# A change to a kernel

A Trainium2 kernel in raw Bass. Each change is traced through the code before it is run; then its result is given, and at the end why.

## The inputs

From the reference program:

~~~python
kernel_name = 'mk_cond_resid_d4_seqx_r4_e90b1c'
~~~

The reference program's inputs, by name, type and shape:

~~~text
x: float32 [128, 64, 1024]
itok_B_8_3872: int32 [128]
itok_B_0_15: int32 [128]
itok_B_6_15: int32 [128]
itok_B_0_2: int32 [128]
L0_cond_log_dt: float32 [64]
L0_cond_C: float32 [64, 64, 2]
L0_cond_log_A_real: float32 [64, 64]
L0_cond_A_imag: float32 [64, 64]
L0_cond_D: float32 [64]
L1_cond_weights: float32 [16, 64, 64]
L2_cond_base_weight: float32 [1024, 1024]
L2_cond_base_bias: float32 [1024]
L2_cond_lora_A_w: float32 [32, 16, 1024]
L2_cond_lora_B_w: float32 [32, 1024, 16]
L3_cond_W: float32 [1024, 1024]
L3_cond_lora_A: float32 [5, 1024, 32]
L3_cond_lora_B_w: float32 [1024, 32]
~~~

## The kernel

This version passes the check below. Parts that the changes do not touch are left out, as marked.

~~~python
import math
import concourse.bass as bass
from concourse import mybir
F32, F32R = mybir.dt.float32, mybir.dt.float32r
I32, U8 = mybir.dt.int32, mybir.dt.uint8
ALU = mybir.AluOpType
ACT = mybir.ActivationFunctionType
B, C, T = 128, 64, 1024
N = 64
P = 128
K8 = T // P
S1 = 16
A2N, R2 = 32, 16
L3N, R3 = 5, 32
AR, LR = A2N * R2, L3N * R3
G = 32
HB = T // 2
TILES = B // 2
KR = 2 * R2 + 2 * R3
KS = 2 * R2 + R3
KC = 2 * R2 + 2
ROUND = 1.5 * 2.0 ** 23
TWO_PI = 6.283184
LOG2E = 1.4426950408889634
LN2_HI, LN2_LO = 0.693145751953125, 1.4286068203094172e-06
WT = T + KR
GW = 3 * P
GROUPS_OF = ((0, GW), (GW, 2 * GW), (2 * GW, WT))
TAIL = T - 2 * GW
QT = T // 4
TOEP = 3 * QT
TFOLD = 3 * QT - P
RAW0 = TOEP + TFOLD - T
LAYOUT_END = 229368
def program(nc, x, steps, cond, adapter, labeler, log_dt, ssm_c, log_a_real, a_imag, ssm_d,
            mix_w, w2, bias2, lora2_a, lora2_b, w3, lora3_a, lora3_b, out):
    base = (nc.sbuf_base + 63) // 64 * 64
    def at(name, shape, dtype, offset):
        size = math.prod(shape[1:]) * mybir.dt.size(dtype)
        assert base + offset + size <= LAYOUT_END, (name, base + offset + size)
        return nc.alloc_sbuf_tensor_at(name, shape, dtype, offset=base + offset), (offset + size + 31) // 32 * 32
# ... lines 42 to 47 left out
    b3t, o = at("b3t", [P, T], F32, o)
    B3_ROWS = slice(2 * R2, KS)
# ... lines 50 to 58 left out
    kern, _ = at("kern", [G, C, G], F32, o_fac_t)
    ramp, _ = at("ramp", [P, T], F32, o_fac_t)
    assert o <= o_lora2
    waste, _ = at("waste", [P, T], F32, o_lora2 + 4 * K8 * AR)
# ... lines 63 to 76 left out
    dcol, o = at("dcol", [G, C], F32, o)
    bias_col, o = at("bias_col", [P, K8], F32, o)
    bias_p3, o = at("bias_p3", [P, K8], F32, o)
    lora_a_raw, o = at("lora_a_raw", [P, AR // P, T], F32, o_phase)
    b2_out, o = at("b2_out", [P, 2, T], F32R, o)
    c_out = []
    for i in range(AR // P + 1):
        t, o = at(f"c_out{i}", [P, LR], F32, o)
        c_out.append(t)
    hmask, o = at("hmask", [P, 2 * R2], F32, o)
    hm, o = at("hm", [KS, P], F32, o)
    hc, hs, hrow = [], [], []
    for name, two, shape, dtype in (("hrow", hrow, [P, P], F32), ("hc", hc, [KC, P], F32), ("hs", hs, [2 * KS, 2, P], F32R)):
        for i in range(2):
            t, o = at(f"{name}{i}", shape, dtype, o)
            two.append(t)
    assert o <= o_p3
    stack, o_stacks = [], o_phase
    for i in range(2):
        t, o_stacks = at(f"stack{i}", [2 * KS, 2, T], F32R, o_stacks)
        stack.append(t)
    bias_parts, _ = at("bias_parts", [1, 2, T], F32R, o_stacks)
    o = o_dense1
    def nat(name, cols, dtype=F32, parts=C):
        nonlocal o
        t, o = at(name, [parts, cols], dtype, o)
        return t
    logs, exps = nat("logs", N + 1), nat("exps", N + 1)
    e_k, e_f, e_q, e_2k = (nat(f"e_{n}", N + 1) for n in "kfqs")
    e_i = nat("e_i", N + 1, I32)
    aim, cri = nat("aim", N), nat("cri", 2 * N)
    decay, angle, em1, turns, frac, sin1, sinh, cosm1, zr, zi, den, nr, ni, tmp, tmp2 = (
        nat(f"n_{n}", N) for n in range(15))
    par = nat("par", 4 * 2 * N)
# ... lines 111 to 116 left out
    xt0, _ = at("xt0", [P, T], F32, o_st + 4 * T)
# ... lines 118 to 120 left out
    for name, to, count, shape, dtype in (
            ("ut", ut, 2, [P, 2, K8, P], F32R),
            ("dt", dt, 2, [P, 2, 2, P], F32R),
            ("utf", utf, 2, [P, 3, P], F32),
            ("toep", toep, 2, [P, 2, TOEP + TFOLD], F32R),
            ("tri", tri, 2, [P, P], F32),
# ... lines 127 to 133 left out
    o = o_p3
    def pair(name, shape, dtype=F32):
        nonlocal o
        two = []
        for i in range(2):
            t, o = at(f"{name}{i}", shape, dtype, o)
            two.append(t)
        return two
    x1_in = pair("x1_in", [P, T])
    x2f = pair("x2f", [P, K8, P])
    x2t = pair("x2t", [P, 2, K8, P], F32R)
    y_out = pair("y_out", [P, T])
    a_gath = pair("a_gath", [P, K8, KR])
    m_gath = pair("m_gath", [P, P])
    c_gath = pair("c_gath", [KC, KR])
    ps = [nc.alloc_psum_tensor(f"ps{i}", [P, T], F32) for i in range(4)]
    kern_d = nc.dram_tensor("kern_d", [C, T + P], F32).ap()
    x1_d = nc.dram_tensor("x1_d", [B, C, T], F32).ap()
    b2_d = nc.dram_tensor("b2_d", [A2N, R2, 2, T], F32).ap()
    c_d = nc.dram_tensor("c_d", [AR + 1, LR], F32).ap()
    def f(ap):
        return ap.bitcast(F32)
    J_W3 = 0
    J_PAR = J_W3 + K8 + 1
    J_D0 = (J_PAR - 1, J_PAR + 1, J_PAR + 2, J_PAR + 3)
    J_A3 = J_D0[-1] + 1
    J_K = J_A3 + K8
    J_D1 = J_K + 2
    J_C = J_D1 + half_t
    J_ROW = J_C + AR // P + 1
    J_B3 = J_ROW + 1
    J_B2 = J_B3 + 1
    JOBS = J_B2 + AR // P
    LA_PS = (2, 3, 1)
    LA_ACT, LA_VECTOR = (4, 5), (0, 1, 2, 3, 6, 7)
    def bank(j):
        return 1 + j % 3 if j < J_D0[0] else j % 4
    def freed(j):
        return j + 1 if j < J_PAR else j
    SMALL, LATER = 3, 7
    CONSTS = 7 + 12 + 1
    FIXED = 3 + 2 * 4 + 5
    sem = nc.alloc_semaphore
    in_small, in_later, in_bias, in_la, in_b2, in_a3, in_b3, in_mix = (
        sem(f"in_{n}") for n in ("small", "later", "bias", "la", "b2", "a3", "b3", "mix"))
    in_w3 = [sem(f"in_w3_{i}") for i in range(K8)]
    in_w2 = [sem(f"in_w2_{i}") for i in range(K8)]
    consts = sem("consts")
    chain = sem("chain")
    pchain = sem("pchain")
    base_ready = sem("base_ready")
    trig_in, trig_out = sem("trig_in"), sem("trig_out")
    part_ready = sem("part_ready")
    fac_sum, fac_mid = sem("fac_sum"), sem("fac_mid")
    la_done, la_vector, la_scalar = sem("la_done"), sem("la_vector"), sem("la_scalar")
    fac_turns, fac_decay = sem("fac_turns"), sem("fac_decay")
    fac_arg, fac_sin, fac_exp = sem("fac_arg"), sem("fac_sin"), sem("fac_exp")
    factors = sem("factors")
    w3_ready, p2_ready = sem("w3_ready"), sem("p2_ready")
    job_done, job_hi = sem("job_done"), sem("job_hi")
    job_free = sem("job_free")
    staged_hi, staged_lo = sem("staged_hi"), sem("staged_lo")
    kern_ready, kern_stored = sem("kern_ready"), sem("kern_stored")
    fixed = sem("fixed")
    stack_copied = sem("stack_copied")
    bias_ready = sem("bias_ready")
    b2_hi, b2_stored = sem("b2_hi"), sem("b2_stored")
    c_stored = sem("c_stored")
    def ready(eng, semaphore, value):
        if not isinstance(value, int) or value > 0:
            eng.wait_ge(semaphore, value)
    x_in = [sem(f"x_in{i}") for i in range(4)]
    x1_stored = [sem(f"x1_stored{i}") for i in range(4)]
    toep_in = [sem(f"toep_in{i}") for i in range(2)]
    toep_hi, toep_lo = sem("toep_hi"), sem("toep_lo")
    ut_ps, ut_hi, ut_lo = sem("ut_ps"), sem("ut_hi"), sem("ut_lo")
    diff_ready, dt_hi, dt_lo = sem("diff_ready"), sem("dt_hi"), sem("dt_lo")
# ... lines 211 to 215 left out
    GROUPS = C // 4
    def over_channels(eng, body):
        for u in range(4):
            body(0, u)
        with eng.Fori(1, GROUPS) as k:
            for u in range(4):
                body(k, u)
    toep_view = bass.AP(tensor=kern_d.tensor, offset=0, ap=[[T + P, C], [1, P], [1, T]])
    b2_rows = b2_d.rearrange("a r h t -> (a r) h t")
    STAGES = [p2[:, :, i * P:(i + 1) * P] for i in range(K8)] + [b2raw[:, :, i * P:(i + 1) * P] for i in range(AR // P)]
    STAGE_JOBS = list(J_D0) + list(range(J_D1, J_D1 + half_t)) + list(range(J_B2, J_B2 + AR // P))
    with nc.Block() as block:
        @block.sync
        def _(sp):
            for to, of in ((logs[:, 0:N], log_a_real), (logs[:, N:N + 1], log_dt.unsqueeze(1)), (aim[:], a_imag)):
                sp.dma_start(to, of).then_inc(in_small, 16)
            def load_p2(i):
                cols = slice(i * P, (i + 1) * P)
                sp.dma_start(p2[:, :, cols], w2.rearrange("(c p) t -> p c t", p=P)[:, :, cols]).then_inc(in_w2[i], 16)
# ... lines 235 to 241 left out
            for i in range(1, K8):
                load_p2(i)
            sp.dma_start(b3t[:], bias2.unsqueeze(0).to_broadcast([P, T])).then_inc(in_bias, 16)
            for c in range(K8):
                sp.dma_start(a3raw[:, c, :].rearrange("p (l r) -> p l r", r=R3),
                             lora3_a.rearrange("l (c p) r -> c p l r", p=P)[c]).then_inc(in_a3, 16)
            for c in range(K8):
                sp.dma_start(b2raw[:, c, :].rearrange("p (a r) -> p a r", r=R2),
                             lora2_b.rearrange("a (c p) r -> c p a r", p=P)[c]).then_inc(in_b2, 16)
            sp.dma_start(b3_raw[:], lora3_b.rearrange("(c p) r -> p c r", p=P)).then_inc(in_b3, 16)
            sp.wait_ge(kern_ready, 1)
            sp.dma_start(kern_d[:, 0:T].rearrange("h (q r) -> q h r", q=G), kern[:]).then_inc(kern_stored, 16)
            sp.wait_ge(job_done, J_C)
            sp.dma_start(lora_a_raw[:], lora2_a.rearrange("(c a) r t -> (a r) c t", c=AR // P)).then_inc(in_la, 16)
            for m in range(AR // P + 1):
                sp.wait_ge(job_free, freed(J_C + m))
                rows = P if m < AR // P else 1
                sp.dma_start(c_d[m * P:m * P + rows], c_out[m][0:rows]).then_inc(c_stored, 16)
            def load_x(k, u):
                if not isinstance(k, int) or k > 0:
                    sp.wait_ge(x1_stored[u], 16 * k)
                sp.dma_start(xt[u][:], x[:, bass.ds(4 * k + u, 1), :].squeeze(1)).then_inc(x_in[u], 16)
            def load_toep(k, u):
                h = 4 * k + u
                ready(sp, toep_hi, h - 1)
                ready(sp, toep_lo, h - 1)
                ready(sp, dt_lo, h - 1)
                sp.dma_start(toep_raw[u % 2][:, RAW0:], toep_view[bass.ds(h, 1), :, :].squeeze(0)).then_inc(toep_in[u % 2], 16)
            def store_x1(k, u):
                sp.wait_ge(x1_ready, 4 * k + u + 1)
                sp.dma_start(x1_d[:, bass.ds(4 * k + u, 1), :].squeeze(1), xt[u][:]).then_inc(x1_stored[u], 16)
            sp.wait_ge(kern_stored, 32)
            for half in range(2):
                sp.dma_start(mix[C * half:C * half + C], mix_w.rearrange("s c d -> c s d")).then_inc(in_mix, 16)
            sp.wait_ge(job_done, J_B3 + 1)
            load_toep(0, 0)
            for m in range(AR // P):
                if m == AR // P - 2:
                    sp.wait_ge(job_done, JOBS - 1)
                    load_x(0, 0)
                sp.wait_ge(job_free, freed(J_B2 + m))
                sp.dma_start(b2_rows[m * P:(m + 1) * P], f(b2_out[:])).then_inc(b2_stored, 16)
            sp.wait_ge(job_done, JOBS)
            for u in range(1, 3):
                load_x(0, u)
                load_toep(0, u)
            def channel(k, u, loads=True):
                if loads or u < 1:
                    load_toep(k + (u + 3) // 4, (u + 3) % 4)
                    load_x(k + (u + 3) // 4, (u + 3) % 4)
                store_x1(k, u)
            for u in range(4):
                channel(0, u)
            with sp.Fori(1, GROUPS - 1) as k:
                for u in range(4):
                    channel(k, u)
            for u in range(4):
                channel(GROUPS - 1, u, loads=False)
                if u == 2:
                    sp.wait_ge(fixed, FIXED)
                    for to, of in ((stack[1][B3_ROWS], stack[0][B3_ROWS]),
                                   (stack[1][KS + 2 * R2:2 * KS, 0], stack[0][KS + 2 * R2:2 * KS, 0]),
                                   (stack[0][KS:KS + 2, 1], bias_parts[:]), (stack[1][KS:KS + 2, 1], bias_parts[:])):
                        sp.dma_start(f(to), f(of)).then_inc(stack_copied, 16)
            sp.wait_ge(stack_copied, 16 * 4)
            for u in range(4):
                sp.wait_ge(x1_stored[u], 16 * GROUPS)
            sp.wait_ge(b2_stored, 16 * (AR // P))
            sp.wait_ge(c_stored, 16 * (AR // P + 1))
        @block.gpsimd
        def _(pool):
            made = [0]
            def const(ins):
                made[0] += 1
                ins.then_inc(consts, 1)
                pool.wait_ge(consts, made[0])
            const(nc.gpsimd.memset(ident[:], 0.0))
            const(nc.gpsimd.affine_select(ident[:], ident[:], pattern=[[-1, P]], base=0, channel_multiplier=1,
                                          compare_op=ALU.not_equal, fill=1.0))
            const(nc.gpsimd.iota(grid[:, 0, :], pattern=[[-G, G]], base=G * (G - 1), channel_multiplier=0,
                                 allow_small_or_imprecise_dtypes=True))
# ... lines 323 to 336 left out
            def link(ins):
                steps_done[0] += 1
                ins.then_inc(pchain, 1)
                pool.wait_ge(pchain, steps_done[0])
            tt = nc.gpsimd.tensor_tensor
            def stage_low(n):
                pool.wait_ge(staged_hi, n + 1)
                tt(staged[n % 2][:, 1], STAGES[n], f(staged[n % 2][:, 0]), ALU.subtract).then_inc(staged_lo, 1)
            def add_identity(weights, landed, added, i):
                block_of = weights[:, i, i * P:(i + 1) * P]
                pool.wait_ge(landed[i], 16)
                tt(block_of, block_of, ident[:], ALU.add).then_inc(added, 1)
# ... lines 349 to 358 left out
            def across(j):
                return part[:, j, :].unsqueeze(2).to_broadcast([P, C, G])
            def steps_of(j):
                return grid[:, j, :].unsqueeze(1).to_broadcast([P, C, G])
# ... lines 363 to 379 left out
            def toep_low(k, u):
                h = 4 * k + u
                pool.wait_ge(toep_hi, h + 1)
                nc.gpsimd.tensor_tensor(toep[u % 2][:, 1, 0:T], toep_raw[u % 2][:, :RAW0 - 1:-1], f(toep[u % 2][:, 0, 0:T]),
                                        ALU.subtract).then_inc(toep_lo, 1)
            def fold(k, u):
                k, u = k + u // 4, u % 4
                pool.wait_ge(toep_in[u % 2], 32 * k + 16 * (u // 2) + 16)
                raw = toep_raw[u % 2]
                tt(raw[:, 0:RAW0], raw[:, RAW0:2 * RAW0], raw[:, RAW0 + QT:2 * RAW0 + QT], ALU.add).then_inc(fold_begun, 1)
                pool.wait_ge(fold_begun, 4 * k + u + 1)
                tt(raw[:, RAW0:TFOLD], raw[:, 2 * RAW0:RAW0 + TFOLD], raw[:, 2 * RAW0 + QT:RAW0 + TFOLD + QT], ALU.add).then_inc(folded, 1)
            def channel(k, u, ahead=True):
                toep_low(k, u)
                if ahead:
                    fold(k, u + 1)
# ... lines 396 to 409 left out
        def _(act):
            def trig(to, scale, bias):
                nc.scalar.activation(to, to, ACT.Sin, scale=scale, bias=bias).then_inc(fac_sin, 1)
            for to, of in ((cri[:], ssm_c.rearrange("h n c -> h (n c)")), (lens_i[:], steps.unsqueeze(1)),
                           (dcol[:], ssm_d.unsqueeze(0).to_broadcast([G, C])),
                           (bias8[:], bias2.rearrange("(c p) -> c p", p=P)),
                           (index[:, 0:B], cond.unsqueeze(0)), (index[:, B:2 * B], adapter.unsqueeze(0)),
                           (index[:, 2 * B:3 * B], labeler.unsqueeze(0))):
                act.dma_start(to, of).then_inc(in_later, 16)
            def high(j, to, of):
                act.wait_ge(job_done, j + 1)
                nc.scalar.activation(to, of, ACT.Copy).then_inc(job_hi, 1)
            def stage_high(n):
                if n < K8:
                    act.wait_ge(p2_ready, n + 1)
                elif n == K8:
                    act.wait_ge(in_b2, 16 * K8)
                if n >= 2:
                    act.wait_ge(job_done, STAGE_JOBS[n - 2] + 1)
                nc.scalar.activation(staged[n % 2][:, 0], STAGES[n], ACT.Copy).then_inc(staged_hi, 1)
# ... lines 430 to 439 left out
            def dense0_high(i):
                high(J_D0[i], dense0[:, 0, i, 0:T], ps[J_D0[i] % 4][:])
# ... lines 442 to 455 left out
            act.wait_ge(fac_decay, 2)
            nc.scalar.activation(fac_t[:], fac_t[:], ACT.Exp).then_inc(fac_exp, 1)
            act.wait_ge(fac_arg, 3)
            trig(fac_w[:], -TWO_PI, phase[:, 5:6])
            act.wait_ge(kern_stored, 32)
            for i in range(half_t):
                stage_high(half_t + i + 2)
                high(J_D1 + i, dense1[:, 0, i, 0:T], ps[(J_D1 + i) % 4][:])
            for m in range(AR // P):
                act.wait_ge(job_done, J_B2 + m + 1)
                if m >= 1:
                    act.wait_ge(b2_stored, 16 * m)
                nc.scalar.activation(b2_out[:, 0], ps[(J_B2 + m) % 4][:], ACT.Copy).then_inc(b2_hi, 1)
                if m + K8 + 2 < len(STAGES):
                    stage_high(m + K8 + 2)
            def split_high(k, u):
                h = 4 * k + u
                act.wait_ge(folded, h + 1)
                ready(act, conv_done, h - 1)
                nc.scalar.activation(tri[u % 2][:], toep_raw[u % 2][:, :TOEP + TFOLD - P - 1:-1], ACT.Copy).then_inc(tri_ready, 1)
                nc.scalar.activation(toep[u % 2][:, 0], toep_raw[u % 2][:, ::-1], ACT.Copy).then_inc(toep_hi, 1)
                act.wait_ge(ut_ps, h + 1)
                xp = ps[0][:].rearrange("p (i b) -> p i b", i=K8)
                nc.scalar.activation(utf[u % 2][:, 0:2], xp[:, 2:4], ACT.Copy)
                nc.scalar.activation(ut[u % 2][:, 0], xp, ACT.Copy).then_inc(ut_hi, 1)
                nc.scalar.activation(utf[u % 2][:, 2], xp[:, K8 - 1], ACT.Copy).then_inc(utf_ready, 1)
                if isinstance(h, int) and h == 0:
                    for i in LA_ACT:
                        act.wait_ge(la_done, i + 1)
                        nc.scalar.activation(lora2_in[:, i, :], ps[LA_PS[i % 3]][:, 0:AR], ACT.Copy).then_inc(la_scalar, 1)
                act.wait_ge(diff_ready, h + 1)
# ... lines 487 to 490 left out
        def _(dve):
            count = [0]
            def link(ins):
                count[0] += 1
                ins.then_inc(chain, 1)
                dve.wait_ge(chain, count[0])
            tt, ts, stt = nc.vector.tensor_tensor, nc.vector.tensor_scalar, nc.vector.scalar_tensor_tensor
            highs = [0]
            def low(j, to, of, high):
                highs[0] += 1
                dve.wait_ge(job_hi, highs[0])
                tt(to, of, f(high), ALU.subtract).then_inc(job_free, 1)
            def p3_low(i):
                low(J_W3 + i, p3[:, 1, i, :], ps[bank(J_W3 + i)][:], p3[:, 0, i, :])
            def exp_parts(z, k, r, q, two_k, ki):
                link(ts(k, z, LOG2E, ROUND, ALU.mult, ALU.add))
                link(ts(k, k, ROUND, -126.0, ALU.subtract, ALU.max))
                link(ts(k, k, 127.0, None, ALU.min))
                link(stt(r, k, -LN2_HI, z, ALU.mult, ALU.add))
                link(stt(r, k, -LN2_LO, r, ALU.mult, ALU.add))
                link(ts(q, r, 1.0 / 40320, None, ALU.mult))
                for n in (5040, 720, 120, 24, 6, 2, 1):
                    link(stt(q, q, 1.0 / n, r, ALU.add, ALU.mult))
                link(ts(ki, k, 127.0, None, ALU.add))
                link(ts(two_k.bitcast(I32), ki, 23, None, ALU.logical_shift_left))
# ... lines 516 to 524 left out
            dve.wait_ge(chain, count[0])
            tt(frac[:], turns[:], tmp[:], ALU.subtract).then_inc(trig_in, 1)
            p3_low(0)
            p3_low(1)
# ... lines 529 to 559 left out
            def both(j):
                return p4[:, j, :, :]
            def twice(t):
                return t[:].unsqueeze(1).to_broadcast([C, 2, N])
# ... lines 564 to 570 left out
            link(tt(both(3), twice(tmp), twice(tmp2), ALU.add))
            nc.vector.tensor_copy(lens[:], lens_i[:]).then_inc(base_ready, 1)
            dve.wait_ge(base_ready, 1)
            dve.wait_ge(consts, CONSTS)
            link(ts(mask[:], ramp[:], lens[:], None, ALU.is_lt))
            mask_made = count[0]
            def bias_products(first, end):
                for c in range(first, end):
                    link(nc.vector.tensor_tensor_reduce(out=waste[:], in0=w3_raw[:, c, :], in1=b3t[:], scale=1.0, scalar=0.0,
                                                        op0=ALU.mult, op1=ALU.add, accum_out=bias_p3[:, c:c + 1]))
# ... lines 581 to 584 left out
            link(nc.vector.tensor_copy(part[:], ps[J_PAR % 4][:, 0:4 * C].rearrange("p (j h) -> p j h", j=4)))
            nc.vector.tensor_copy(bias_col[:], ps[J_PAR % 4][:, 4 * C:4 * C + K8]).then_inc(part_ready, 1)
            def reduced(to, of, j):
                link(ts(to, of, phase[:, j:j + 1], ROUND, ALU.add, ALU.add))
                stt(to, to, ROUND, of, ALU.subtract, ALU.subtract).then_inc(fac_arg, 1)
            bias_products(2, 5)
            dve.wait_ge(fac_turns, 1)
            reduced(fac_u[:], fac_v[:], 0)
            bias_products(5, K8)
            nc.vector.memset(waste[:, 0:1], 0.0).then_inc(bias_ready, 1)
            def dense0_low(i):
                low(J_D0[i], dense0[:, 1, i, 0:T], ps[J_D0[i] % 4][:], dense0[:, 0, i, 0:T])
# ... lines 597 to 599 left out
            def across(j):
                return part[:, j, :].unsqueeze(2).to_broadcast([P, C, G])
# ... lines 602 to 610 left out
            dense0_low(3)
            def copied(j, to, of, scale=None):
                dve.wait_ge(job_done, j + 1)
                if scale is None:
                    return nc.vector.tensor_copy(to, of)
                return ts(to, of, scale, None, ALU.mult)
            for i in range(K8):
                copied(J_A3 + i, lora3_in[:, i, :], ps[(J_A3 + i) % 4][:, 0:LR]).then_inc(job_free, 1)
                if i == 0:
                    dve.wait_ge(fac_turns, 2)
# ... lines 621 to 625 left out
            for i in range(2):
                j = J_K + i
                dve.wait_ge(job_done, j + 1)
                nc.vector.tensor_copy(kern[:, i * C // 2:(i + 1) * C // 2, :],
                                      ps[j % 4][0:G, :].rearrange("q (h r) -> q h r", r=G)).then_inc(job_free, 1)
            dve.wait_ge(job_free, freed(J_K + 1))
            link(ts(dcol[:], dcol[:], 1.0, last[:], ALU.add, ALU.mult))
            tt(kern[:, :, G - 1], kern[:, :, G - 1], dcol[:], ALU.add).then_inc(kern_ready, 1)
            for i in range(half_t):
                low(J_D1 + i, dense1[:, 1, i, 0:T], ps[(J_D1 + i) % 4][:], dense1[:, 0, i, 0:T])
            for m in range(AR // P + 1):
                rows = P if m < AR // P else 1
                copied(J_C + m, c_out[m][0:rows], ps[(J_C + m) % 4][0:rows, 0:LR]).then_inc(job_free, 1)
            copied(J_ROW, b3t[0:1], ps[J_ROW % 4][0:1, :]).then_inc(job_free, 1)
            copied(J_B3, b3t[B3_ROWS], ps[J_B3 % 4][0:R3, :], 0.5).then_inc(job_free, 1)
            made = [0]
            def fix(ins):
                made[0] += 1
                ins.then_inc(fixed, 1)
                dve.wait_ge(fixed, made[0])
            fix(nc.vector.memset(hmask[:], 0.0))
            for b in range(2):
                fix(nc.vector.memset(hmask[b * C:(b + 1) * C, b * R2:(b + 1) * R2], 1.0))
            for v in range(2):
                fix(nc.vector.memset(hrow[v][:], 0.0))
                for b in range(2):
                    fix(nc.vector.tensor_copy(hc[v][2 * R2:KC, b * C:(b + 1) * C],
                                              ident[2 * R2:KC, 2 * R2 + b:2 * R2 + b + 1].to_broadcast([2, C])))
                fix(nc.vector.memset(f(hs[v][KS:KS + 2, 1]), 1.0))
            for m in range(AR // P):
                dve.wait_ge(b2_hi, m + 1)
                tt(b2_out[:, 1], ps[(J_B2 + m) % 4][:], f(b2_out[:, 0]), ALU.subtract).then_inc(job_free, 1)
            def a2_copied(i):
                dve.wait_ge(la_done, i + 1)
                nc.vector.tensor_copy(lora2_in[:, i, :], ps[LA_PS[i % 3]][:, 0:AR]).then_inc(la_vector, 1)
            def transposed_low(k, u):
                h = 4 * k + u
                dve.wait_ge(utf_ready, h + 1)
                tt(ut[u % 2][:, 1], ps[0][:].rearrange("p (i b) -> p i b", i=K8), f(ut[u % 2][:, 0]),
                   ALU.subtract).then_inc(ut_lo, 1)
                dve.wait_ge(toep_hi, h + 1)
                tt(toep[u % 2][:, 1, T:], toep_raw[u % 2][:, RAW0 - 1::-1], f(toep[u % 2][:, 0, T:]), ALU.subtract)
                ready(dve, dt_lo, h)
                tt(udiff[:], ps[0][:, 0:QT].rearrange("p (i b) -> p i b", i=2), utf[u % 2][:, 0:2], ALU.subtract).then_inc(diff_ready, 1)
                dve.wait_ge(dt_hi, h + 1)
                tt(dt[u % 2][:, 1], udiff[:], f(dt[u % 2][:, 0]), ALU.subtract).then_inc(dt_lo, 1)
            def masked(k, u):
                h = 4 * k + u
                y, shared = ps[2 + u % 2], ps[1][:, (u % 2) * HB:(u % 2) * HB + QT]
                dve.wait_ge(conv_done, h + 1)
                ready(dve, unfold_done, h)
                nc.vector.tensor_copy(shared_in[:], shared).then_inc(shared_out, 1)
                dve.wait_ge(chain, mask_made)
                nc.vector.copy_predicated(xt[u][:, 0:HB], mask[:, 0:HB], y[:, 0:HB])
                dve.wait_ge(shared_out, h + 1)
                tt(y[:, HB:HB + QT], y[:, HB:HB + QT], shared_in[:], ALU.add)
                tt(y[:, HB + QT:T], y[:, HB + QT:T], shared_in[:], ALU.subtract).then_inc(unfold_done, 1)
                dve.wait_ge(unfold_done, h + 1)
                dve.sem_inc(mask_begun, 1)
                nc.vector.copy_predicated(xt[u][:, HB:T], mask[:, HB:T], y[:, HB:T]).then_inc(x1_ready, 1)
            def channel(k, u, ahead=True):
                if ahead:
                    transposed_low(k + (u + 1) // 4, (u + 1) % 4)
                masked(k, u)
            for i in (0, 1, 2, 3):
                a2_copied(i)
            transposed_low(0, 0)
            for i in (6, 7):
                a2_copied(i)
            for u in range(4):
                channel(0, u)
            with dve.Fori(1, GROUPS - 1) as k:
                for u in range(4):
                    channel(k, u)
            dve.wait_ge(b2_stored, 16 * (AR // P))
            constant = (((stack[0][B3_ROWS, 0], b3t[B3_ROWS], None), (stack[0][B3_ROWS, 1], b3t[B3_ROWS], stack[0][B3_ROWS, 0])),
                        ((stack[0][KS + 2 * R2:2 * KS, 0], b3t[B3_ROWS], None),),
                        ((bias_parts[:, 0], b3t[0:1], None), (bias_parts[:, 1], b3t[0:1], bias_parts[:, 0])))
            for u in range(4):
                channel(GROUPS - 1, u, ahead=u < 3)
                if u < 3:
                    for to, of, high in constant[u]:
                        fix(nc.vector.tensor_copy(to, of) if high is None else tt(to, of, f(high), ALU.subtract))
            assert made[0] == FIXED
        @block.tensor
        def _(pe):
            mm = nc.tensor.matmul
            PASSES = ((0, 0), (0, 1), (1, 0))
            def job(j):
                if j < J_D0[0]:
                    if j >= 3:
                        pe.wait_ge(job_free, freed(j - 3))
                elif j < J_D0[0] + 4:
                    pass
                elif j - 4 == J_PAR:
                    pe.wait_ge(part_ready, 1)
                else:
                    pe.wait_ge(job_free, freed(j - 4))
                return ps[bank(j)]
            def over_chunks(out_ap, lhs, rhs):
                for i in range(K8):
                    ins = mm(out_ap, lhs(i), rhs(i), start=i == 0, stop=i == K8 - 1)
                return ins
            stages = [0]
            def split_job(j, between=None):
                n = stages[0]
                stages[0] += 1
# ... lines 733 to 743 left out
            def transpose_w3(i):
                t = job(J_W3 + i)
                pe.wait_ge(w3_ready, i + 1)
                for c in range(K8):
                    ins = nc.tensor.transpose(t[:, c * P:(c + 1) * P], w3_raw[:, c, i * P:(i + 1) * P], ident[:])
                ins.then_inc(job_done, 1)
# ... lines 750 to 753 left out
            for c in range(K8):
                if c + 3 < K8:
                    transpose_w3(c + 3)
                pe.wait_ge(job_free, freed(J_W3 + c))
                pe.wait_ge(staged_lo, 1)
                for half in range(2):
# ... lines 760 to 764 left out
            def parameters():
                t = job(J_PAR)
                pe.wait_ge(base_ready, 1)
                pe.wait_ge(in_later, 16 * LATER)
                for q in range(4):
                    nc.tensor.transpose(t[:, q * C:(q + 1) * C], par[:, q * 2 * N:(q + 1) * 2 * N], ident[0:C, 0:C])
                nc.tensor.transpose(t[:, 4 * C:4 * C + K8], bias8[:], ident[0:K8, 0:K8]).then_inc(job_done, 1)
# ... lines 772 to 806 left out
            def transpose_x(k, u):
                h = 4 * k + u
                pe.wait_ge(x_in[u], 16 * k + 16)
                ready(pe, ut_lo, h)
                ready(pe, diff_ready, h)
                for i in range(K8):
                    ins = nc.tensor.transpose(ps[0][:, i * P:(i + 1) * P], xt[u][:, i * P:(i + 1) * P], ident[:])
                ins.then_inc(ut_ps, 1)
# ... lines 815 to 858 left out
            def channel(k, u, ahead=True):
                if ahead:
                    transpose_x(k + (u + 1) // 4, (u + 1) % 4)
                convolve(k, u)
# ... lines 863 to 873 left out
    x2_ps, x2_copied, x2_hi, x2_lo = (sem(f"x2_{n}") for n in ("ps", "copied", "hi", "lo"))
    h2_ps, hrow_ready = sem("h2_ps"), sem("hrow_ready")
    h_turned, h2_ready = sem("h_turned"), sem("h2_ready")
    h_ps, h_sum, h_hi, h_lo = sem("h_ps"), sem("h_sum"), sem("h_hi"), sem("h_lo")
# ... lines 878 to 883 left out
    PAIRS = TILES // 2
# ... lines 885 to 887 left out
    def over_tiles(eng, body):
        for v in range(2):
            body(0, v)
        with eng.Fori(1, PAIRS - 1) as k:
            for v in range(2):
                body(k, v)
        for v in range(2):
            body(PAIRS - 1, v)
    def a_parts(v):
        return [(a_gath[v][:, i * half_t:(i + 1) * half_t], w[:, :, :, T:WT]) for i, w in enumerate((dense0, dense1))]
    def exists(k, v):
        return not isinstance(k, int) or 2 * k + v < TILES
    with nc.Block() as block:
        @block.sync
        def _(sp):
            def load_x1(k, v):
                k, v = k + v // 2, v % 2
                n = 2 * k + v
                ready(sp, x2_ps, n - 1)
                sp.dma_start(x1_in[v][:], x1_rows[bass.ds(n, 1)].squeeze(0)).then_inc(x1_landed[v], 16)
            def load_stack(k, v):
                k, v = k + v // 2, v % 2
                n = 2 * k + v
                ready(sp, y_ps, n - 1)
                for b in range(2):
                    a = sp.value_load(index[0:1, bass.ds(2 * n + b + B, 1)], min_val=0, max_val=A2N - 1)
                    l = sp.value_load(index[0:1, bass.ds(2 * n + b + 2 * B, 1)], min_val=0, max_val=L3N - 1)
                    rows = slice(b * R2, (b + 1) * R2)
                    cols = slice(2 * R2, KS)
                    sp.dma_start(f(stack[v][rows]), b2_d[bass.ds(a, 1)].squeeze(0)).then_inc(stack_landed[v], 16)
                    sp.dma_start(f(stack[v][KS + b * R2:KS + (b + 1) * R2, 0]),
                                 b2_d[bass.ds(a, 1), :, 0, :].squeeze(0)).then_inc(stack_landed[v], 16)
                    sp.dma_start(c_gath[v][rows, cols], c_adapters[bass.ds(a, 1), :, bass.ds(l * R3, R3)].squeeze(0)).then_inc(c_landed[v], 16)
                    sp.dma_start(c_gath[v][2 * R2 + b:2 * R2 + b + 1, cols], c_d[AR:AR + 1, bass.ds(l * R3, R3)]).then_inc(c_landed[v], 16)
            def tile(k, v):
                if exists(k, v + 2):
                    load_x1(k, v + 2)
                n = 2 * k + v
                sp.wait_ge(y_left, n + 1)
                sp.wait_ge(y_right, n + 1)
                sp.dma_start(out_rows[bass.ds(n, 1)].squeeze(0), y_out[v][:]).then_inc(y_stored[v], 16)
                if exists(k, v + 2):
                    load_stack(k, v + 2)
            for v in range(2):
                load_x1(0, v)
            sp.wait_ge(c_zeroed, 2)
            for v in range(2):
                load_stack(0, v)
            over_tiles(sp, tile)
            for v in range(2):
                sp.wait_ge(y_stored[v], 16 * PAIRS)
        @block.gpsimd
        def _(pool):
            for v in range(2):
                nc.gpsimd.memset(m_gath[v][:], 0.0).then_inc(gfixed, 1)
            for v in range(2):
                nc.gpsimd.memset(c_gath[v][:], 0.0).then_inc(c_zeroed, 1)
            pool.wait_ge(gfixed, 2)
            pool.wait_ge(c_zeroed, 2)
            def gather(k, v):
                k, v = k + v // 2, v % 2
                n = 2 * k + v
                ready(pool, x2_ps, n - 1)
                for b in range(2):
                    s = pool.value_load(index[0:1, bass.ds(2 * n + b, 1)], min_val=0, max_val=S1 - 1)
                    rows = slice(b * C, (b + 1) * C)
                    ins = nc.gpsimd.tensor_copy(m_gath[v][rows, b * C:(b + 1) * C], mix[rows, bass.ds(s, 1), :].squeeze(1))
                ins.then_inc(gathered_m, 1)
                pool.wait_ge(gathered_m, n + 1)
                ready(pool, a_lo, n - 1)
                for b in range(2):
                    a = pool.value_load(index[0:1, bass.ds(2 * n + b + B, 1)], min_val=0, max_val=A2N - 1)
                    l = pool.value_load(index[0:1, bass.ds(2 * n + b + 2 * B, 1)], min_val=0, max_val=L3N - 1)
                    nc.gpsimd.tensor_copy(a_gath[v][:, :, b * R2:(b + 1) * R2], lora2_in[:, :, bass.ds(a * R2, R2)])
                    c = 2 * R2 + b * R3
                    ins = nc.gpsimd.tensor_copy(a_gath[v][:, :, c:c + R3], lora3_in[:, :, bass.ds(l * R3, R3)])
                ins.then_inc(gathered_a, 1)
                pool.wait_ge(gathered_a, n + 1)
            def place_low(k, v):
                k, v = k + v // 2, v % 2
                n = 2 * k + v
                pool.wait_ge(a_hi, n + 1)
                for of, to in a_parts(v):
                    ins = nc.gpsimd.tensor_tensor(to[:, 1], of, f(to[:, 0]), ALU.subtract)
                ins.then_inc(a_lo, 1)
                pool.wait_ge(a_lo, n + 1)
            gather(0, 0)
            place_low(0, 0)
            gather(0, 1)
            def tile(k, v):
                if exists(k, v + 1):
                    place_low(k, v + 1)
                if exists(k, v + 2):
                    gather(k, v + 2)
            over_tiles(pool, tile)
        @block.scalar
        def _(act):
            def x2_high(k, v):
                k, v = k + v // 2, v % 2
                n = 2 * k + v
                act.wait_ge(x2_copied, n + 1)
                ready(act, y_ps, n - 1)
                nc.scalar.activation(x2t[v][:, 0], x2f[v][:], ACT.Copy).then_inc(x2_hi, 1)
            def place_high(k, v):
                k, v = k + v // 2, v % 2
                n = 2 * k + v
                ready(act, h2_ps, n)
                act.wait_ge(gathered_a, n + 1)
                for of, to in a_parts(v):
                    ins = nc.scalar.activation(to[:, 0], of, ACT.Copy)
                ins.then_inc(a_hi, 1)
            def tile(k, v):
                if exists(k, v + 1):
                    x2_high(k, v + 1)
                    place_high(k, v + 1)
                n = 2 * k + v
                act.wait_ge(hrow_ready, n + 1)
                if not isinstance(k, int) or k > 0:
                    act.wait_ge(y_stored[v], 16 * k)
                nc.scalar.activation(y_out[v][:, T - TAIL:T], ps[3][:, 0:TAIL], ACT.Copy).then_inc(tail_out, 1)
                act.wait_ge(y_ps, n + 1)
                first, end = GROUPS_OF[0]
                nc.scalar.activation(y_out[v][:, first:end], ps[2][:, 0:end - first], ACT.Copy).then_inc(y_left, 1)
            place_high(0, 0)
            x2_high(0, 0)
            over_tiles(act, tile)
        @block.vector
        def _(dve):
            tt = nc.vector.tensor_tensor
            def x2_copy(k, v):
                k, v = k + v // 2, v % 2
                n = 2 * k + v
                dve.wait_ge(x2_ps, n + 1)
                ready(dve, x2_lo, n - 1)
                nc.vector.tensor_copy(x2f[v][:], ps[0][:].rearrange("p (i m) -> p i m", i=K8)).then_inc(x2_copied, 1)
                dve.wait_ge(x2_hi, n + 1)
                tt(x2t[v][:, 1], x2f[v][:], f(x2t[v][:, 0]), ALU.subtract).then_inc(x2_lo, 1)
            def adapter_inputs(k, v):
                n = 2 * k + v
                dve.wait_ge(h2_ps, n + 1)
                ready(dve, h_turned, n - 1)
                low = ps[3][:, TAIL:TAIL + KR]
                for b in range(2):
                    rows = slice(b * C, (b + 1) * C)
                    nc.vector.tensor_copy(hrow[v][rows, 2 * R2:KS], low[rows, 2 * R2 + b * R3:2 * R2 + (b + 1) * R3])
                tt(hrow[v][:, 0:2 * R2], low[:, 0:2 * R2], hmask[:], ALU.mult).then_inc(hrow_ready, 1)
                dve.wait_ge(h_turned, n + 1)
                ready(dve, h_ps, n - 1)
                turned = ps[1][0:KS, v * HB + P:v * HB + 2 * P]
                ready(dve, h_lo, n)
                nc.vector.tensor_copy(hm[:], turned)
                nc.vector.tensor_copy(hc[v][0:2 * R2], turned[0:2 * R2]).then_inc(h2_ready, 1)
            def low_rank(k, v):
                n = 2 * k + v
                dve.wait_ge(h_ps, n + 1)
                dve.wait_ge(h2_ready, n + 1)
                tt(hm[2 * R2:KS], hm[2 * R2:KS], ps[1][2 * R2:KS, v * HB + 2 * P:v * HB + 3 * P], ALU.add).then_inc(h_sum, 1)
                dve.wait_ge(h_sum, n + 1)
                ready(dve, y_ps, n - 1)
                nc.vector.tensor_copy(hs[v][0:KS], hm[:].unsqueeze(1).to_broadcast([KS, 2, P])).then_inc(h_hi, 1)
                dve.wait_ge(h_hi, n + 1)
                tt(hs[v][KS:2 * KS, 0], hm[:], f(hs[v][0:KS, 0]), ALU.subtract).then_inc(h_lo, 1)
            def tile(k, v):
                if exists(k, v + 1):
                    x2_copy(k, v + 1)
                adapter_inputs(k, v)
                low_rank(k, v)
                n = 2 * k + v
                dve.wait_ge(y_ps, n + 1)
                if not isinstance(k, int) or k > 0:
                    dve.wait_ge(y_stored[v], 16 * k)
                first, end = GROUPS_OF[1]
                nc.vector.tensor_copy(y_out[v][:, first:end], ps[2][:, HB:HB + end - first])
                dve.wait_ge(tail_out, n + 1)
                tail = y_out[v][:, T - TAIL:T]
                tt(tail, tail, ps[3][:, HB:HB + TAIL], ALU.add).then_inc(y_right, 1)
            x2_copy(0, 0)
            over_tiles(dve, tile)
        @block.tensor
        def _(pe):
            mm = nc.tensor.matmul
            PASSES = ((0, 0), (0, 1), (1, 0))
            def mixing(k, v):
                k, v = k + v // 2, v % 2
                n = 2 * k + v
                pe.wait_ge(x1_landed[v], 16 * k + 16)
                pe.wait_ge(gathered_m, n + 1)
                ready(pe, x2_copied, n)
                for i in range(K8):
                    ins = mm(ps[0][:, i * P:(i + 1) * P], x1_in[v][:, i * P:(i + 1) * P], m_gath[v][:], start=True, stop=True)
                ins.then_inc(x2_ps, 1)
            def turn(k, v):
                n = 2 * k + v
                pe.wait_ge(hrow_ready, n + 1)
                ready(pe, h_sum, n - 1)
                nc.tensor.transpose(ps[1][:, v * HB + P:v * HB + 2 * P], hrow[v][:], ident[:]).then_inc(h_turned, 1)
            def adapters(k, v):
                pe.wait_ge(c_landed[v], 64 * k + 64)
                pe.wait_ge(h2_ready, 2 * k + v + 1)
                mm(ps[1][0:KR, v * HB + 2 * P:v * HB + 3 * P], c_gath[v][:], hc[v][:], start=True, stop=True).then_inc(h_ps, 1)
            def dense(k, v):
                n = 2 * k + v
                outs = (ps[2][:, 0:GW], ps[2][:, HB:HB + GW], ps[3][:, 0:WT - 2 * GW])
                def group(g, chunks):
                    first, end = GROUPS_OF[g]
                    for i in chunks:
                        w = (dense0, dense1)[i // half_t]
                        for a, b in PASSES:
                            ins = mm(outs[g], x2t[v][:, a, i, :], w[:, b, i % half_t, first:end],
                                     start=i == a == b == 0, stop=g == 2 and i == K8 - 1 and a == 1)
                    return ins
                pe.wait_ge(x2_lo, n + 1)
                pe.wait_ge(a_lo, n + 1)
                ready(pe, hrow_ready, n)
                ready(pe, tail_out, n)
                group(2, range(K8)).then_inc(h2_ps, 1)
                ready(pe, y_left, n)
                group(0, range(K8))
                turn(k, v)
                ready(pe, y_right, n)
                group(1, range(half_t))
                adapters(k, v)
                group(1, range(half_t, K8))
                pe.wait_ge(h_lo, n + 1)
                pe.wait_ge(stack_landed[v], 64 * k + 64)
                for j, rows in ((0, 2 * KS), (1, KS + 2)):
                    for g, to in enumerate((outs[0], outs[1], ps[3][:, HB:HB + TAIL])):
                        first = GROUPS_OF[g][0]
                        end = min(GROUPS_OF[g][1], T)
                        ins = mm(to, hs[v][0:rows, j, :], stack[v][0:rows, j, first:end], start=g == 2 and j == 0, stop=j == 1)
                ins.then_inc(y_ps, 1)
            def tile(k, v):
                if exists(k, v + 1):
                    mixing(k, v + 1)
                dense(k, v)
            mixing(0, 0)
            over_tiles(pe, tile)
_INS = ["x", "itok_B_8_3872", "itok_B_0_15", "itok_B_6_15", "itok_B_0_2", "L0_cond_log_dt", "L0_cond_C",
        "L0_cond_log_A_real", "L0_cond_A_imag", "L0_cond_D", "L1_cond_weights", "L2_cond_base_weight",
        "L2_cond_base_bias", "L2_cond_lora_A_w", "L2_cond_lora_B_w", "L3_cond_W", "L3_cond_lora_A", "L3_cond_lora_B_w"]
def kernel(**inputs):
# ... lines 1129 to 1133 left out
    for name in _INS:
        a = np.ascontiguousarray(inputs[name])
        arrays[f"in_{name}"] = a
        args.append(nc.dram_tensor(f"in_{name}", a.shape, mybir.dt.from_np(a.dtype), kind="ExternalInput").ap())
    args.append(nc.dram_tensor("out_0", (B, C, T), F32, kind="ExternalOutput").ap())
# ... lines 1139 to 1142 left out
~~~

## The check

Each version is built for the chip and then run in the instruction-level simulator with its race detector on. The run must end, and the outputs must be finite and agree with the reference within bounds. A version can fail by a data race, a semaphore race, a deadlock, NaN or inf, wrong values, a read of memory that it has not written, or a refusal by the build. The simulator fills memory that was never written with NaN and refuses most reads of bytes that still belong to an earlier tile.

## Change 1, to the kernel above

~~~diff
--- before.py
+++ after.py
@@ -86,7 +86,7 @@
     hmask, o = at("hmask", [P, 2 * R2], F32, o)
     hm, o = at("hm", [KS, P], F32, o)
     hc, hs, hrow = [], [], []
-    for name, two, shape, dtype in (("hrow", hrow, [P, P], F32), ("hc", hc, [KC, P], F32), ("hs", hs, [2 * KS, 2, P], F32R)):
+    for name, two, shape, dtype in (("hrow", hrow, [P, P], F32), ("hc", hc, [P, P], F32), ("hs", hs, [2 * KS, 2, P], F32R)):
         for i in range(2):
             t, o = at(f"{name}{i}", shape, dtype, o)
             two.append(t)
@@ -95,7 +95,6 @@
     for i in range(2):
         t, o_stacks = at(f"stack{i}", [2 * KS, 2, T], F32R, o_stacks)
         stack.append(t)
-    bias_parts, _ = at("bias_parts", [1, 2, T], F32R, o_stacks)
     o = o_dense1
     def nat(name, cols, dtype=F32, parts=C):
         nonlocal o
@@ -145,12 +144,14 @@
     y_out = pair("y_out", [P, T])
     a_gath = pair("a_gath", [P, K8, KR])
     m_gath = pair("m_gath", [P, P])
-    c_gath = pair("c_gath", [KC, KR])
+    c_gath = pair("c_gath", [P, P])
     ps = [nc.alloc_psum_tensor(f"ps{i}", [P, T], F32) for i in range(4)]
     kern_d = nc.dram_tensor("kern_d", [C, T + P], F32).ap()
     x1_d = nc.dram_tensor("x1_d", [B, C, T], F32).ap()
     b2_d = nc.dram_tensor("b2_d", [A2N, R2, 2, T], F32).ap()
     c_d = nc.dram_tensor("c_d", [AR + 1, LR], F32).ap()
+    b3_d = nc.dram_tensor("b3_d", [R3, 2, T], F32).ap()
+    row_d = nc.dram_tensor("row_d", [2, T], F32).ap()
     def f(ap):
         return ap.bitcast(F32)
     J_W3 = 0
@@ -172,7 +173,7 @@
         return j + 1 if j < J_PAR else j
     SMALL, LATER = 3, 7
     CONSTS = 7 + 12 + 1
-    FIXED = 3 + 2 * 4 + 5
+    FIXED = 3 + 2 * 5
     sem = nc.alloc_semaphore
     in_small, in_later, in_bias, in_la, in_b2, in_a3, in_b3, in_mix = (
         sem(f"in_{n}") for n in ("small", "later", "bias", "la", "b2", "a3", "b3", "mix"))
@@ -195,6 +196,7 @@
     staged_hi, staged_lo = sem("staged_hi"), sem("staged_lo")
     kern_ready, kern_stored = sem("kern_ready"), sem("kern_stored")
     fixed = sem("fixed")
+    split_const, const_stored = sem("split_const"), sem("const_stored")
     stack_copied = sem("stack_copied")
     bias_ready = sem("bias_ready")
     b2_hi, b2_stored = sem("b2_hi"), sem("b2_stored")
@@ -257,6 +259,9 @@
                 sp.wait_ge(job_free, freed(J_C + m))
                 rows = P if m < AR // P else 1
                 sp.dma_start(c_d[m * P:m * P + rows], c_out[m][0:rows]).then_inc(c_stored, 16)
+            sp.wait_ge(split_const, 4)
+            sp.dma_start(row_d.unsqueeze(0), f(b2_out[0:1])).then_inc(const_stored, 16)
+            sp.dma_start(b3_d, f(b2_out[B3_ROWS])).then_inc(const_stored, 16)
             def load_x(k, u):
                 if not isinstance(k, int) or k > 0:
                     sp.wait_ge(x1_stored[u], 16 * k)
@@ -292,22 +297,21 @@
                 store_x1(k, u)
             for u in range(4):
                 channel(0, u)
+            sp.wait_ge(la_done, K8)
+            sp.wait_ge(b2_stored, 16 * (AR // P))
+            sp.wait_ge(c_stored, 16 * (AR // P + 1))
+            for v in range(2):
+                for to, of in ((stack[v][B3_ROWS], b3_d), (stack[v][KS + 2 * R2:2 * KS, 0], b3_d[:, 0]),
+                               (stack[v][KS:KS + 2, 1], row_d)):
+                    sp.dma_start(f(to), of).then_inc(stack_copied, 16)
             with sp.Fori(1, GROUPS - 1) as k:
                 for u in range(4):
                     channel(k, u)
             for u in range(4):
                 channel(GROUPS - 1, u, loads=False)
-                if u == 2:
-                    sp.wait_ge(fixed, FIXED)
-                    for to, of in ((stack[1][B3_ROWS], stack[0][B3_ROWS]),
-                                   (stack[1][KS + 2 * R2:2 * KS, 0], stack[0][KS + 2 * R2:2 * KS, 0]),
-                                   (stack[0][KS:KS + 2, 1], bias_parts[:]), (stack[1][KS:KS + 2, 1], bias_parts[:])):
-                        sp.dma_start(f(to), f(of)).then_inc(stack_copied, 16)
-            sp.wait_ge(stack_copied, 16 * 4)
+            sp.wait_ge(stack_copied, 16 * 6)
             for u in range(4):
                 sp.wait_ge(x1_stored[u], 16 * GROUPS)
-            sp.wait_ge(b2_stored, 16 * (AR // P))
-            sp.wait_ge(c_stored, 16 * (AR // P + 1))
         @block.gpsimd
         def _(pool):
             made = [0]
@@ -465,6 +469,8 @@
                 act.wait_ge(job_done, J_B2 + m + 1)
                 if m >= 1:
                     act.wait_ge(b2_stored, 16 * m)
+                else:
+                    act.wait_ge(const_stored, 32)
                 nc.scalar.activation(b2_out[:, 0], ps[(J_B2 + m) % 4][:], ACT.Copy).then_inc(b2_hi, 1)
                 if m + K8 + 2 < len(STAGES):
                     stage_high(m + K8 + 2)
@@ -638,6 +644,12 @@
                 copied(J_C + m, c_out[m][0:rows], ps[(J_C + m) % 4][0:rows, 0:LR]).then_inc(job_free, 1)
             copied(J_ROW, b3t[0:1], ps[J_ROW % 4][0:1, :]).then_inc(job_free, 1)
             copied(J_B3, b3t[B3_ROWS], ps[J_B3 % 4][0:R3, :], 0.5).then_inc(job_free, 1)
+            dve.wait_ge(job_free, freed(J_B3 + 1))
+            for rows in (slice(0, 1), B3_ROWS):
+                nc.vector.tensor_copy(b2_out[rows, 0], b3t[rows]).then_inc(split_const, 1)
+            dve.wait_ge(split_const, 2)
+            for rows in (slice(0, 1), B3_ROWS):
+                tt(b2_out[rows, 1], b3t[rows], f(b2_out[rows, 0]), ALU.subtract).then_inc(split_const, 1)
             made = [0]
             def fix(ins):
                 made[0] += 1
@@ -648,6 +660,7 @@
                 fix(nc.vector.memset(hmask[b * C:(b + 1) * C, b * R2:(b + 1) * R2], 1.0))
             for v in range(2):
                 fix(nc.vector.memset(hrow[v][:], 0.0))
+                fix(nc.vector.memset(hc[v][:], 0.0))
                 for b in range(2):
                     fix(nc.vector.tensor_copy(hc[v][2 * R2:KC, b * C:(b + 1) * C],
                                               ident[2 * R2:KC, 2 * R2 + b:2 * R2 + b + 1].to_broadcast([2, C])))
@@ -697,15 +710,8 @@
             with dve.Fori(1, GROUPS - 1) as k:
                 for u in range(4):
                     channel(k, u)
-            dve.wait_ge(b2_stored, 16 * (AR // P))
-            constant = (((stack[0][B3_ROWS, 0], b3t[B3_ROWS], None), (stack[0][B3_ROWS, 1], b3t[B3_ROWS], stack[0][B3_ROWS, 0])),
-                        ((stack[0][KS + 2 * R2:2 * KS, 0], b3t[B3_ROWS], None),),
-                        ((bias_parts[:, 0], b3t[0:1], None), (bias_parts[:, 1], b3t[0:1], bias_parts[:, 0])))
             for u in range(4):
                 channel(GROUPS - 1, u, ahead=u < 3)
-                if u < 3:
-                    for to, of, high in constant[u]:
-                        fix(nc.vector.tensor_copy(to, of) if high is None else tt(to, of, f(high), ALU.subtract))
             assert made[0] == FIXED
         @block.tensor
         def _(pe):
@@ -1084,7 +1090,7 @@
             def adapters(k, v):
                 pe.wait_ge(c_landed[v], 64 * k + 64)
                 pe.wait_ge(h2_ready, 2 * k + v + 1)
-                mm(ps[1][0:KR, v * HB + 2 * P:v * HB + 3 * P], c_gath[v][:], hc[v][:], start=True, stop=True).then_inc(h_ps, 1)
+                mm(ps[1][:, v * HB + 2 * P:v * HB + 3 * P], c_gath[v][:], hc[v][:], start=True, stop=True).then_inc(h_ps, 1)
             def dense(k, v):
                 n = 2 * k + v
                 outs = (ps[2][:, 0:GW], ps[2][:, HB:HB + GW], ps[3][:, 0:WT - 2 * GW])
~~~

### Trace

1. The diff, hunk by hunk.
 - `hc` goes from `[KC, P]` to `[P, P]`, still 512 bytes per partition.
 - `bias_parts` is removed.
 - `c_gath` goes from `[KC, KR]` to `[P, P]`.
 - DRAM tensors `b3_d` `[32, 2, T]` and `row_d` `[2, T]` are added.
 - `FIXED` goes from 16 to 13.
 - Semaphores `split_const` and `const_stored` are added.
 - SP, after the `c_d` stores: `wait_ge(split_const, 4)`, then two stores out of `b2_out`.
 - SP, after `channel(0, u)`: waits on `la_done`, `b2_stored` and `c_stored`, then six loads into `stack`. The old block at `u == 2` and two end waits go, and the `stack_copied` target becomes 96.
 - ACT: at `m == 0`, `wait_ge(const_stored, 32)` before `b2_out` is written.
 - DVE, after `copied(J_B3, ...)`: a wait on `job_free`, two copies, a wait on `split_const`, two subtracts.
 - DVE: a memset of `hc[v]`. The `constant` block and its `b2_stored` wait go.
 - PE: `adapters` writes `ps[1][:, ...]` in place of `ps[1][0:KR, ...]`.

2. Layout. `hc` keeps its bytes per partition. `c_gath` grows from 384 to 512 bytes, 256 bytes for the pair, and the region total cannot be formed because lines of the layout are left out. Each `stack` is 2*1024*4 = 8192 bytes, so the pair covers `o_phase` to `o_phase + 16384`, exactly the bytes of `lora_a_raw` (4*1024*4 = 16384). `b2_out` starts right after it and does not overlap `stack`.

3. `FIXED`. `hmask` gives 1 + 2 = 3. Each `v` gives `hrow`, `hc`, two copies into `hc` and the `hs` memset, so 5. 3 + 2*5 = 13, which agrees with `assert made[0] == FIXED`. The memset of `hc` precedes the copies into rows 32 to 33, and `fix` waits after each one, so the ones survive.

4. `adapters`. K is now 128. Rows 34 to 127 of `hc` are zeroed by the new memset. All of `c_gath` is zeroed by `nc.gpsimd.memset(c_gath[v][:], 0.0)`, and SP loads after `sp.wait_ge(c_zeroed, 2)`. The output is 128 rows by 128 fp32 columns inside one bank. Are rows 96 to 127 or columns beyond 64 read anywhere? `low_rank` reads only `ps[1][2 * R2:KS, ...]`, so the extra rows have no reader. `start=True` clears the bits of the bank's last quadrant too, but the Trainium skill's PSUM page states that bits are cleared and not data, and nothing accumulates there. Closed.

5. The added DVE lines come after `copied(J_B3, b3t[B3_ROWS], ps[...], 0.5).then_inc(job_free, 1)`. The first of them is `dve.wait_ge(job_free, freed(J_B3 + 1))`. What value is that, and who reaches it? `freed(j)` returns `j + 1` for `j < J_PAR`, else `j`. With K8 = 8: `J_PAR = 9`, `J_D0 = (8, 10, 11, 12)`, `J_A3 = 13`, `J_K = 21`, `J_D1 = 23`. `half_t` is not printed; the `(dense0, dense1)[i // half_t]` indexing over K8 chunks gives 4. Then `J_C = 27`, `J_ROW = 32`, `J_B3 = 33`, `J_B2 = 34`. So the wait asks for `freed(34)` = 34.

6. Count of `job_free` increments that DVE has issued by then: 8 from `p3_low`, 4 from `dense0_low`, 8 from the `J_A3` copies, 2 from `kern`, 4 from `J_D1`, 5 from `J_C`, 1 from `J_ROW`, 1 from `J_B3`. The sum is 33. Job 9 (`J_PAR`) increments `part_ready` instead. Jobs 0 to 33 less one is also 33, so 33 is reached and 34 is not. The value of `half_t` cancels out of this.

7. Could `freed` mean one job earlier, so that 34 is met? Compare `dve.wait_ge(job_free, freed(J_K + 1))`, placed right after the copy of job `J_K + 1`: it asks for 22, and 8 + 4 + 8 + 2 = 22. So `freed(j)` is the count once job `j` itself is freed. SP agrees: `sp.wait_ge(job_free, freed(J_C + m))` guards the read of `c_out[m]`, which that very job's copy writes. The new wait therefore names job `J_B3 + 1`, that is, `J_B2`.

8. Could another engine supply the 34th increment? Among printed lines `job_free` is incremented only on DVE. Some lines are left out. If one of them gave a spare increment, the count would run one ahead and the SP stores guarded by `freed(J_C + m)` and `freed(J_B2 + m)` would read `c_out` and `b2_out` before they were written, against the passing baseline. The 34th increment is thus `tt(b2_out[:, 1], ...).then_inc(job_free, 1)` for `m = 0`.

9. That `tt` stands later on the same DVE queue, behind the wait. It also needs `b2_hi`, which ACT gives only after `act.wait_ge(const_stored, 32)`. SP gives that only after `split_const` reaches 4, and DVE makes those increments after the blocked wait. DVE waits on itself, and ACT and SP wait behind it. No schedule opens this.

10. The remaining places, briefly. `b2_out` rows 0 and 32 to 63 are written after `job_done` passes `J_B3`, so the earlier PE jobs have ended. The stores' shapes match: `[1, 2, T]` and `[32, 2, T]`. SP's loads into `stack` wait for `la_done` = 8, after the reads of `lora_a_raw`. `const_stored` 32 is the full count of its two DMAs, so these `b3_d` and `row_d` bytes land before the loads, since `b2_stored` follows from ACT's wait. `stack_copied` 96 is six DMAs of 16. No second fault shows.

11. Forecast: the build-time shapes look legal and no new access precedes the blocked wait, so the first failure is the self-wait on DVE at 34 with 33 reached. It is certain on every schedule, and the run is expected to stop with DVE, ACT, SP and then PE waiting.

Verdict before the run: it deadlocks (chance of passing: 3 in 100).

### Result

The version deadlocked.

~~~text
DeadlockException: Deadlock detected!
simulate(): machine quiescent with 66 timeline(s) still parked — deadlock:
  core 0 I-1092: parked on SemWait { wait: SyncWait { sync_type: semaphore, id: 146, ant_name: Some("job_free"), wait_mode: sem_ge_imm, wait_value: Some(34), wait_reg: None }, receive_overhead_ns: 7 }
  core 0 I-215: parked on SemWait { wait: SyncWait { sync_type: semaphore, id: 152, ant_name: Some("split_const"), wait_mode: sem_ge_imm, wait_value: Some(4), wait_reg: None }, receive_overhead_ns: 0 }
  core 0 I-2199: parked on SemWait { wait: SyncWait { sync_type: semaphore, id: 148, ant_name: Some("staged_lo"), wait_mode: sem_ge_imm, wait_value: Some(11), wait_reg: None }, receive_overhead_ns: 29 }
[cut]
~~~

## Trying a fix

Steps 5 to 9 found it: I-1092 is DVE's `job_free` wait for 34, with 33 reachable, and I-215 is SP's `split_const` wait for 4. `staged_lo` at 11 is likely PE downstream; the list is cut. The wait must name `J_B3` itself.

~~~diff
--- before.py
+++ after.py
@@ -645,5 +645,5 @@
             copied(J_ROW, b3t[0:1], ps[J_ROW % 4][0:1, :]).then_inc(job_free, 1)
             copied(J_B3, b3t[B3_ROWS], ps[J_B3 % 4][0:R3, :], 0.5).then_inc(job_free, 1)
-            dve.wait_ge(job_free, freed(J_B3 + 1))
+            dve.wait_ge(job_free, freed(J_B3))
             for rows in (slice(0, 1), B3_ROWS):
                 nc.vector.tensor_copy(b2_out[rows, 0], b3t[rows]).then_inc(split_const, 1)
~~~

`freed(J_B3)` is 33, exactly what DVE's own queue supplies, and it still covers both copies into `b3t` before they are split. `split_const` then reaches 4, both constant stores issue and ACT passes `const_stored`. The remaining risk is a fault that the deadlock hid: the larger `c_gath` against left-out layout lines, or the early loads into `stack` over memory still in use. Printed waits cover the known readers, so a pass is likely. Chance of passing: 88 in 100.

The patched version passed the check.

The pass confirms that 33 can be reached where the wait stands, and that the new stores, loads and shapes hold in the simulator; the patched version was not run on a chip. The patch cures the fault: the wait still orders both writes of `b3t` before their reads, and nothing of the change is given up. No other printed wait has the slip. That `staged_lo` at 11 is PE's was a guess at left-out lines, which the pass does not settle.

## Why change 1 failed

The deciding rule comes from the code: a wait must not ask for an increment that its own engine issues later. Before the change, DVE read `b3t` in the last group, after `dve.wait_ge(b2_stored, 16 * (AR // P))`, which the job `J_B2` increments precede. A chip would hang as well: the Trainium skill's tensor-engine page gives VectorE a strict FIFO queue, and its page on hangs names unsatisfiable semaphore waits (not run).

The trace in hindsight. The forecast was right, by the true cause. Steps 5 to 9 decided it, and the recount agrees. The 8 from `p3_low` and 4 from `dense0_low` rest partly on left-out calls, and `half_t` is inferred; step 7's check against `freed(J_K + 1)`, 22, supports the two counts, and the target in the message bears out 4 for `half_t`. Step 4 asks about "columns beyond 64"; `low_rank` reads all 128 columns of rows 32 to 63, but the step's conclusion concerns the extra rows and stands. Step 10's `la_done` claim rests on left-out lines, and so does the try's sentence that printed waits cover the known readers. The patched version, with the same new buffers and loads and the other new waits unchanged, passed in the simulator, so the open doubts on space, `adapters` and `stack` are settled there. The trace named no second fault, and the run showed none.

To carry over. When a change inserts a semaphore wait between steps of an engine that also increments that semaphore, count the increments which that engine issues before it and those which other engines can give while it is blocked, and evaluate the helper that gives the target, here `freed`, at the exact index.
